# A change to a kernel

A Trainium2 kernel in Tile for eight cores. Each change is traced through the code before it is run; then its result is given, and at the end why.

## The inputs

From the reference program:

~~~python
kernel_name = 'mk_vit_tower_d1_tok_img256_r4_7624f6'
~~~

The reference program's inputs, by name, type and shape, before any split over the cores:

~~~text
x: bfloat16 [4, 64, 64, 64]
L0_tok_conv1_w: bfloat16 [16, 64]
L0_tok_conv1_b: bfloat16 [16]
L0_tok_bn_gamma: bfloat16 [16]
L0_tok_bn_beta: bfloat16 [16]
L0_tok_bn_mean: bfloat16 [16]
L0_tok_bn_var: bfloat16 [16]
L0_tok_conv2_w: bfloat16 [9, 16]
L0_tok_conv2_b: bfloat16 [9]
L0_attn_Wq: bfloat16 [64, 64]
L0_attn_bq: bfloat16 [64]
L0_attn_Wk: bfloat16 [64, 64]
L0_attn_bk: bfloat16 [64]
L0_attn_Wv: bfloat16 [64, 64]
L0_attn_bv: bfloat16 [64]
L0_attn_Wo: bfloat16 [64, 64]
L0_attn_bo: bfloat16 [64]
L0_ffn_gate_w: bfloat16 [64, 8]
L0_ffn_gate_b: bfloat16 [8]
L0_ffn_w1: bfloat16 [8, 64, 256]
L0_ffn_b1: bfloat16 [8, 256]
L0_ffn_w2: bfloat16 [8, 256, 64]
L0_ffn_b2: bfloat16 [8, 64]
~~~

## The kernel

This version passes the check below.

~~~python
import numpy as np
import ml_dtypes
import concourse.bass as bass
import concourse.tile as tile
from concourse import mybir
from concourse.libnrt import PhysicalAddress, logical_to_physical_core_id
from concourse.replica_groups import get_dma_mask_from_physical
F32 = mybir.dt.float32
BF = mybir.dt.bfloat16
AF = mybir.ActivationFunctionType
OP = mybir.AluOpType
AX = mybir.AxisListType
ET = mybir.EngineType
G = [list(range(8))]
BIG = 1.0e20
CAP = 2560
def input_shard_spec():
    return {"x": (("core_a", "core_b"), None, None, None)}
def _route(arm, r):
    me = arm.logical
    p = logical_to_physical_core_id(me - me % 8 + r, arm.node_id_4)
    q = PhysicalAddress.from_phys(p)
    return q.pnc, q.rid, get_dma_mask_from_physical(int(arm) % 128, p)
def _mask_between(arm, src, dst):
    base = arm.logical - arm.logical % 8
    a = logical_to_physical_core_id(base + src, arm.node_id_4)
    b = logical_to_physical_core_id(base + dst, arm.node_id_4)
    return get_dma_mask_from_physical(a, b)
def _consts():
    p = np.arange(128)
    ident = np.eye(128, dtype=np.float32)
    key = (p % 32) * 4 + p // 32
    lt = (key[:, None] < key[None, :]).astype(np.float32)
    bdiag = (p[:, None] // 32 == p[None, :] // 32).astype(np.float32)
    tie = np.zeros((128, 128), np.float32)
    tie[:, 0:8] = 8 - np.arange(8)[None, :]
    tie[0:8, 8:16] = np.eye(8)
    tie[0:8, 16:24] = -BIG * (1 - np.eye(8))
    tie[0, 32] = 1.0
    cen = np.eye(128, dtype=np.float32)
    cen[63, 0:64] -= 1.0
    cen[127, 64:128] -= 1.0
    sel = np.zeros((2, 64, 4, 2, 64), np.float32)
    for e in range(8):
        sel[:, e, e // 2, e % 2, :] = 1.0
    spread = np.zeros((128, 128), np.float32)
    for o in range(17):
        spread[o, o::32] = 1.0
    return np.concatenate([ident, bdiag, spread, tie, lt, cen, sel.reshape(128, 512)], axis=1).astype(ml_dtypes.bfloat16)
def kernel(tc, ins, outs):
    nc = tc.nc
    V, S, T, P = nc.vector, nc.scalar, nc.tensor, nc.gpsimd
    mm = T.matmul
    out = outs[0]
    cst_d = nc.inline_tensor(_consts(), name="cst_d")
    before = (np.arange(8)[None, :] < np.arange(8)[:, None]).astype(np.float32)
    bef_d = nc.inline_tensor(before.astype(ml_dtypes.bfloat16), name="bef_d")
    with (
        tc.sbuf_pool(name="sb", bufs=1) as sb,
        tc.sbuf_pool(name="wk", bufs=2) as wk,
        tc.psum_pool(name="ps", bufs=1) as ps,
    ):
        def t(shape, dt, name):
            return sb.tile(shape, dt, name=name)
        def psS():
            return ps.tile([128, 1024], F32, name="Sx", tag="S", bufs=2)
        def psH(shape=(128, 512), dt=F32):
            return ps.tile(list(shape), dt, name="Hx", tag="H", bufs=2)
        UY = ps.tile([128, 1024], F32, name="UY")
        region = tc.manual_schedule(engines={ET.PE, ET.Activation, ET.DVE, ET.Pool, ET.SP})
        region.__enter__()
        S.preload_act_table_set("natural_log_exp_and_others")
        xin = ins["x"]
        xc = t([64, 4, 2, 512], BF, "xc")
        xcv = xin[0].rearrange("c (q g r) w -> c q g (r w)", q=4, g=2)
        xo = t([128, 18, 64], BF, "xo")
        par = t([32, 14], BF, "par")
        w1T = t([64, 32], BF, "w1T")
        cst = t([128, 1280], BF, "cst")
        V.memset(w1T[:], 0.0)
        V.memset(par[:], 0.0)
        V.memset(par[:, 0:1], 1.0)
        V.memset(par[:, 4:5], 1.0)
        warm = t([128, 512], BF, "warm")
        V.memset(warm[:], 0.0)
        V.memset(xo[0:32, 0:1, :], 0.0)
        V.memset(xo[96:128, 17:18, :], 0.0)
        def col(v):
            return v[:].unsqueeze(1)
        nc.sync.dma_start(out=xc[:, :, 0, :], in_=xcv[:, :, 0, :])
        S.dma_start(out=w1T[:, 0:16], in_=ins["L0_tok_conv1_w"].rearrange("o c -> c o"))
        nc.sync.dma_start(out=xc[:, :, 1, :], in_=xcv[:, :, 1, :])
        S.dma_start(out=cst[:, 0:512], in_=cst_d[:, 0:512])
        for k, nm in enumerate(("bn_var", "bn_gamma", "bn_mean", "conv1_b", "bn_beta")):
            (P if k % 2 else S).dma_start(out=par[0:16, k:k + 1], in_=col(ins["L0_tok_" + nm]))
        S.dma_start(out=par[0:16, 5:14], in_=ins["L0_tok_conv2_w"].rearrange("k o -> o k"))
        P.dma_start(out=par[16:17, 5:14], in_=ins["L0_tok_conv2_b"][:].unsqueeze(0))
        pid = nc.sync.partition_id()
        chan = bass.ds((pid % 2) * 32, 32)
        for q in range(4):
            lo, hi = q * 16 - 1, q * 16 + 17
            a, b = max(lo, 0), min(hi, 64)
            nc.sync.dma_start(
                out=xo[q * 32:q * 32 + 32, a - lo:a - lo + b - a, :],
                in_=xin[0, chan, a:b, :])
        wqkv = t([64, 3, 64], BF, "wqkv")
        bqkv = t([64, 3, 1], BF, "bqkv")
        for k, nm in enumerate("qkv"):
            nc.sync.dma_start(out=wqkv[:, k, :], in_=ins["L0_attn_W" + nm][:, :])
            P.dma_start(out=bqkv[:, k, :], in_=col(ins["L0_attn_b" + nm]))
        wo = t([64, 64], BF, "wo")
        nc.sync.dma_start(out=wo[:], in_=ins["L0_attn_Wo"][:, :])
        bo_bc = t([128, 64], BF, "bo_bc")
        nc.sync.dma_start(out=bo_bc[:], in_=ins["L0_attn_bo"][:].unsqueeze(0).to_broadcast([128, 64]))
        ident = cst[:, 0:128]
        bdiag = cst[:, 128:256]
        tie = cst[:, 384:392]
        nc.sync.dma_start(out=cst[:, 512:1280], in_=cst_d[:, 512:1280])
        lt = cst[:, 512:640]
        cen = cst[:, 640:768]
        sel = cst[:, 768:1280].rearrange("p (k m) -> p k m", k=4)
        gw = t([128, 8], BF, "gw")
        for h in range(2):
            nc.sync.dma_start(out=gw[64 * h:64 * h + 64], in_=ins["L0_ffn_gate_w"][:, :])
        w1 = t([128, 4, 256], BF, "w1")
        w1s = t([128, 4, 256], BF, "w1s")
        w1v = ins["L0_ffn_w1"].rearrange("(k e) d f -> e d k f", e=2)
        b1v = ins["L0_ffn_b1"].rearrange("(k e) f -> e k f", e=2)
        for h in range(2):
            nc.sync.dma_start(out=w1[64 * h:64 * h + 64], in_=w1v[h])
        w2 = t([128, 2, 8, 64], BF, "w2")
        for c in range(2):
            nc.sync.dma_start(out=w2[:, c], in_=ins["L0_ffn_w2"][:, c * 128:c * 128 + 128, :].rearrange("e f d -> f e d"))
        b2p = t([128, 64], BF, "b2p")
        P.memset(b2p[:], 0.0)
        nc.sync.dma_start(out=b2p[0:8, :], in_=ins["L0_ffn_b2"][:, :])
        bef = t([128, 8], BF, "bef")
        nc.sync.dma_start(out=bef[:], in_=bef_d[bass.ds(pid, 1), :].to_broadcast([128, 8]))
        eps = t([128, 1], F32, "eps")
        V.memset(eps[:], 1e-5)
        Yt = t([128, 16, 66], BF, "Yt")
        V.memset(Yt[:, :, 0:1], 0.0)
        V.memset(Yt[:, :, 65:66], 0.0)
        ones = t([128, 128], BF, "ones")
        P.memset(ones[:], 1.0)
        nhalf = t([128, 16], F32, "nhalf")
        V.memset(nhalf[:], -0.5)
        e0 = t([64, 1], F32, "e0")
        xx = t([128, 2, 2, 512], BF, "xx")
        xkv = [xx[:, g, 0, :].rearrange("p (t w) -> p t w", w=64) for g in range(2)]
        for g in range(2):
            V.memset(xkv[g][:, :, 63:64], 1.0)
        wrm = psS()
        for k in range(8):
            mm(wrm[:, (k % 2) * 512:(k % 2) * 512 + 512], warm[:, 0:128], warm[:], start=True, stop=True)
        spf = t([32, 128], F32, "spf")
        V.tensor_copy(spf[:], cst[0:32, 256:384])
        lnp = t([32, 4], F32, "lnp")
        S.activation(lnp[:, 2:3], par[:, 0:1], AF.Ln, bias=eps[0:32])
        S.activation(lnp[:, 3:4], lnp[:, 2:3], AF.Exp, scale=-0.5)
        tb = t([32, 1], F32, "tb")
        V.tensor_sub(tb[:], par[:, 3:4], par[:, 2:3])
        V.tensor_mul(lnp[:, 0:1], lnp[:, 3:4], par[:, 1:2])
        V.scalar_tensor_tensor(lnp[:, 1:2], tb[:], lnp[:, 0:1], par[:, 4:5], op0=OP.mult, op1=OP.add)
        psb = psH()
        mm(psb[:, 0:2], spf[:], lnp[:, 0:2], start=True, stop=True)
        pc2 = psH()
        mm(pc2[:, 0:9], cst[0:32, 256:384], par[:, 5:14], start=True, stop=True)
        sbias = t([128, 2], F32, "sbias")
        V.tensor_copy(sbias[:], psb[:, 0:2])
        c2s = t([128, 9], F32, "c2s")
        V.tensor_copy(c2s[:], pc2[:, 0:9])
        stat = t([128, 9, 128], BF, "stat")
        pconv = psS()
        for g in range(2):
            for q in range(4):
                mm(pconv[q * 32:q * 32 + 32, g * 512:g * 512 + 512], w1T[:], xc[:, q, g, :],
                   start=True, stop=True, tile_position=(0, q * 32))
        for g in range(2):
            S.activation(Yt[:, g * 8:g * 8 + 8, 1:65],
                         pconv[:, g * 512:g * 512 + 512].rearrange("p (r w) -> p r w", w=64),
                         AF.Relu, bias=sbias[:, 1:2], scale=sbias[:, 0:1])
        for i in range(3):
            V.tensor_tensor(stat[:, 3 * i:3 * i + 3, :], c2s[:, 3 * i:3 * i + 3].unsqueeze(2).to_broadcast([128, 3, 128]),
                            bdiag.unsqueeze(1).to_broadcast([128, 3, 128]), op=OP.mult)
        V.tensor_copy(e0[:], cst[0:64, 0:1])
        hps = [UY[:, 0:512], UY[:, 512:1024]]
        hv = [hps[k].rearrange("p (t w) -> p t w", w=64) for k in range(2)]
        TAPS = ((0, 1), (2, 5), (3, 4), (6, 7), (8,))
        wds, prs = {}, {}
        def wd_mm(n):
            g, taps = n // 5, TAPS[n % 5]
            wds[n] = psS()
            for z, k in enumerate(taps):
                j = k % 3
                mm(wds[n][:, z * 512:z * 512 + 512], stat[:, k, :],
                   Yt[:, 8 * g:8 * g + 8, 2 - j:66 - j], start=True, stop=True)
        def xrow(g, k):
            i = k // 3
            return xo[:, i + 8 * g:i + 8 * g + 8, :].rearrange("p r w -> p (r w)")
        def inv_mul(n):
            g, m = n // 5, n % 5
            taps = TAPS[m]
            wd = wds.pop(n)
            pr = wk.tile([128, 2, 8, 64], BF, name="pr", bufs=6)
            prs[n] = pr
            prf = pr[:].rearrange("p z r w -> p z (r w)")
            if m in (0, 2, 3):
                wb = wk.tile([128, 2, 512], BF, name="wb")
                S.activation(wb[:].rearrange("p z f -> p (z f)"), wd[:], AF.Copy)
                if m == 2:
                    P.tensor_tensor(prf[:, 0], xrow(g, taps[0]), wb[:, 0], op=OP.mult)
                    V.tensor_tensor(prf[:, 1], xrow(g, taps[1]), wb[:, 1], op=OP.mult)
                else:
                    V.tensor_tensor(prf, xrow(g, taps[0]).unsqueeze(1).to_broadcast([128, 2, 512]), wb[:], op=OP.mult)
            else:
                for z, k in enumerate(taps):
                    V.tensor_tensor(prf[:, z], xrow(g, k), wd[:, z * 512:z * 512 + 512], op=OP.mult)
        def inv_acc(g, k, pr, start=False, stop=False):
            j = k % 3
            ho = hv[g]
            if j == 1:
                mm(ho, ident, pr, start=start, stop=stop, skip_group_check=True)
            elif j == 0:
                mm(ho[:, :, 1:64], ident, pr[:, :, 0:63], start=start, stop=stop, skip_group_check=True)
            else:
                mm(ho[:, :, 0:63], ident, pr[:, :, 1:64], start=start, stop=stop, skip_group_check=True)
        def inv_step(n):
            g, m = n // 5, n % 5
            inv_mul(n)
            if m == 3:
                V.tensor_tensor(prs[n][:], prs[n][:], prs[n - 3][:], op=OP.add)
            if n + 2 < 10:
                wd_mm(n + 2)
            if m == 2:
                inv_acc(g, 4, prs[n][:, 1], start=True)
            if m == 3:
                inv_acc(g, 2, prs[n - 2][:, 0])
                inv_acc(g, 5, prs[n - 2][:, 1])
            if m == 4:
                inv_acc(g, 3, prs[n - 2][:, 0])
        def inv_end(g):
            inv_acc(g, 6, prs[5 * g + 3][:, 0])
            inv_acc(g, 7, prs[5 * g + 3][:, 1])
            inv_acc(g, 8, prs[5 * g + 4][:, 0], stop=True)
        h0b = t([128, 16, 64], F32, "h0b")
        hsb = t([128, 16, 64], F32, "hsb")
        xcq = t([128, 8, 64], F32, "xcq")
        lnt = {}
        def ln_stats(g):
            st = t([128, 8, 6], F32, f"st{g}")
            for k in range(8):
                V.bn_stats(st[:, k, :], hps[g][:, k * 64:k * 64 + 64])
            ms, d, va, rs, nm, lv = (t([128, 8], F32, f"{x}{g}") for x in ("ms", "dl", "va", "rs", "nm", "lv"))
            V.tensor_sub(d[:], st[:, :, 1], st[:, :, 4])
            V.tensor_add(va[:], st[:, :, 2], st[:, :, 5])
            V.scalar_tensor_tensor(d[:], d[:], 0.25, d[:], op0=OP.mult, op1=OP.mult)
            V.scalar_tensor_tensor(va[:], va[:], 1.0 / 64.0, d[:], op0=OP.mult, op1=OP.add)
            S.activation(lv[:], va[:], AF.Ln, bias=eps[:])
            S.activation(rs[:], lv[:], AF.Exp, scale=-0.5)
            V.tensor_add(ms[:], st[:, :, 1], st[:, :, 4])
            V.scalar_tensor_tensor(xcq[:, 4:8], ms[:, 4:8].unsqueeze(2).to_broadcast([128, 4, 64]), -0.5, hv[g][:, 4:8, :], op0=OP.mult, op1=OP.add)
            V.scalar_tensor_tensor(nm[:], ms[:], -0.5, rs[:], op0=OP.mult, op1=OP.mult)
            V.tensor_tensor(xkv[g][:, 4:8, 0:63], xcq[:, 4:8, 0:63], rs[:, 4:8].unsqueeze(2).to_broadcast([128, 4, 63]), op=OP.mult)
            for k in range(4):
                S.activation(xkv[g][:, k, 0:63], hv[g][:, k, 0:63], AF.Identity, bias=nm[:, k:k + 1], scale=rs[:, k:k + 1])
        def keep_h(g):
            S.activation(hsb[:, 8 * g:8 * g + 8, :], hv[g], AF.Copy)
            P.tensor_tensor(h0b[:, 8 * g:8 * g + 8, :], hsb[:, 8 * g:8 * g + 8, :], bo_bc[:].unsqueeze(1).to_broadcast([128, 8, 64]), op=OP.add)
        qT = t([128, 16, 128], BF, "qT")
        qTv = qT[:].rearrange("p (u h) k -> p h u k", h=2)
        xTv = [xx[:, g, 1, :].rearrange("p (u k) -> p u k", k=128) for g in range(2)]
        def turn(g):
            ptx = psH((128, 1024), BF)
            for u in range(4):
                T.transpose(ptx[:, u * 128:u * 128 + 128], xx[:, g, 0, u * 128:u * 128 + 128], ident)
            V.tensor_copy(xx[:, g, 1, :], ptx[:, 0:512])
        def query(g):
            for h in range(2):
                pq = psH()
                mm(pq[:], aT[64 * h:64 * h + 64, :], xTv[g][64 * h:64 * h + 64], start=True, stop=True)
                o, i = qTv[:, h, 4 * g:4 * g + 4, :], pq[:].rearrange("p (u k) -> p u k", k=128)
                if h:
                    S.activation(o, i, AF.Copy)
                else:
                    V.tensor_copy(o, i)
        xx2 = t([128, 2, 2, 512], BF, "xx2")
        def swap(g):
            with tc.collective(replica_groups=G, shared_outs=[xx2[:, g]], sems=1, stream=f"x{g}") as cc:
                for arm in tc.SwitchCoreId([ET.Pool]):
                    pnc, rid, msk = _route(arm, arm.logical % 8 ^ 1)
                    cc.remote_dma(xx2[:, g], xx[:, g], remote_sem=cc.sems[0], pid=pnc, routing_id=rid, dma_engine_mask=msk)
                cc.wait_inc(cc.sems[0], bin(msk).count("1"), acquire=[xx2[:, g]])
        def XK(s, q):
            return (xx, xx2)[s][:, q // 8, 0, (q % 8) * 64:(q % 8) * 64 + 64]
        def XT(s, u):
            return (xx, xx2)[s][:, u // 4, 1, (u % 4) * 128:(u % 4) * 128 + 128]
        wf = t([64, 3, 64], F32, "wf")
        wkm = t([64, 64], F32, "wkm")
        aT = t([128, 128], BF, "aT")
        wov = t([128, 65], BF, "wov")
        mq = t([128, 2], BF, "mq")
        def weights_qk():
            P.tensor_tensor(wf[:], wqkv[:], wqkv[:, :, 63:64].to_broadcast([64, 3, 64]), op=OP.subtract)
            P.tensor_copy(wkm[:], wf[:, 1, :])
            P.tensor_copy(wf[:, 0, 63:64], bqkv[:, 0, :])
            P.tensor_copy(wkm[:, 63:64], bqkv[:, 1, :])
            P.tensor_copy(wf[:, 2, 63:64], bqkv[:, 2, :])
            pw = psH()
            for h in range(2):
                for c in range(2):
                    mm(pw[64 * h:64 * h + 64, 64 * c:64 * c + 64], wf[:, 0, :], wf[:, 1, :], start=True, stop=True, tile_position=(0, 64 * h))
                mm(pw[64 * h:64 * h + 64, 192:193], wf[:, 0, :], e0[:], start=True, stop=True, tile_position=(0, 64 * h))
                mm(pw[64 * h:64 * h + 64, 193:194], wkm[:], e0[:], start=True, stop=True, tile_position=(0, 64 * h))
            V.tensor_scalar(aT[:], pw[:, 0:128], 0.125, None, op0=OP.mult)
            V.tensor_copy(mq[:], pw[:, 192:194])
        def weights_v():
            pwo = psH((128, 1024), BF)
            T.transpose(pwo[0:64, 0:64], wo[:], ident[0:64, 0:64])
            woT = t([64, 64], F32, "woT")
            V.tensor_copy(woT[:], pwo[0:64, 0:64])
            pv = psH()
            for h in range(2):
                mm(pv[64 * h:64 * h + 64, 0:64], wf[:, 2, :], woT[:], start=True, stop=True, tile_position=(0, 64 * h))
            V.tensor_copy(wov[:, 0:64], pv[:, 0:64])
            V.tensor_copy(wov[0:64, 64:65], cst[0:64, 63:64])
            V.tensor_copy(wov[64:128, 64:65], cst[64:128, 127:128])
        gws = t([128, 8], BF, "gws")
        def weights_ffn():
            for n in range(2):
                pf1 = psH()
                mm(pf1[:], cen, w1[:, 2 * n:2 * n + 2, :], start=True, stop=True)
                V.tensor_copy(w1s[:, 2 * n:2 * n + 2, :], pf1[:].rearrange("p (k f) -> p k f", k=2))
            for h in range(2):
                nc.sync.dma_start(out=w1s[64 * h + 63:64 * h + 64], in_=b1v[h:h + 1])
            pgw = psH()
            mm(pgw[:, 0:8], cen, gw[:], start=True, stop=True)
            V.tensor_copy(gws[0:64], pgw[0:64, 0:8])
            gwh = t([128, 8], BF, "gwh")
            V.tensor_copy(gwh[64:128], pgw[64:128, 0:8])
            V.tensor_tensor(gws[64:128], pgw[64:128, 0:8], gwh[64:128], op=OP.subtract)
            nc.sync.dma_start(out=gws[63:64], in_=ins["L0_ffn_gate_b"][:].unsqueeze(0))
        rmask = t([128, 16], F32, "rmask")
        def row_mask():
            pm = [psH(), psH()]
            for k in range(16):
                h = k % 2
                mm(pm[h][:, (k // 2) * 2:(k // 2) * 2 + 2], XT(0, k // 2)[64 * h:64 * h + 64], mq[64 * h:64 * h + 64, :], start=True, stop=True)
            msk2 = t([128, 16, 2], F32, "msk2")
            for h in range(2):
                V.tensor_scalar(msk2[:].rearrange("p (u h) c -> p h u c", h=2)[:, h],
                                pm[h][:, 0:16].rearrange("p (u c) -> p u c", c=2), 0.0, None, op0=OP.not_equal)
            V.tensor_mul(rmask[:], msk2[:, :, 0], msk2[:, :, 1])
        h1 = t([128, 16, 64], F32, "h1")
        ysc = t([128, 16, 64], F32, "ysc")
        oneh = t([128, 16, 2, 64], BF, "oneh")
        lm = t([128, 16, 8], F32, "lm")
        P.memset(oneh[:], 0.0)
        cum = t([128, 17, 8], F32, "cum")
        P.memset(cum[:, 0, :], 0.0)
        allc = t([128, 8, 8], BF, "allc")
        cnt = t([128, 8], BF, "cnt")
        gate = t([128, 16], F32, "gate")
        def send_counts():
            V.tensor_copy(cnt[:], cum[:, 16, :])
            with tc.collective(replica_groups=G, shared_outs=[allc[:]], sems=1, stream="y") as cc:
                inc = cc.remote_dma_broadcast_einops(allc[:], cnt[:], remote_sem=cc.sems[0], repeat="R p f -> S p R f")
                cc.wait_inc(cc.sems[0], inc, acquire=[allc[:]])
        def keep():
            ex = t([128, 16, 8], F32, "ex")
            S.activation(ex[:], lm[:], AF.Exp)
            sm = t([128, 16], F32, "sm")
            sc = t([128, 16], F32, "sc")
            V.tensor_reduce(sm[:], ex[:], axis=AX.X, op=OP.add)
            V.reciprocal(sc[:], sm[:])
            offs = t([128, 8, 8], BF, "offs")
            V.tensor_tensor(offs[:], allc[:], bef[:].unsqueeze(2).to_broadcast([128, 8, 8]), op=OP.mult)
            pp = psH()
            mm(pp[:, 0:8], lt, cnt[:], start=True, stop=False)
            for r in range(8):
                mm(pp[:, 0:8], ones[:], offs[:, r, :], start=False, stop=(r == 7))
            kp = t([128, 16, 8], F32, "kp")
            V.tensor_tensor(kp[:], cum[:, 1:17, :], pp[:, 0:8].unsqueeze(1).to_broadcast([128, 16, 8]), op=OP.add)
            V.scalar_tensor_tensor(kp[:], kp[:], float(CAP), oneh[:, :, 0, 0:8], op0=OP.is_le, op1=OP.mult)
            V.tensor_reduce(gate[:], kp[:], axis=AX.X, op=OP.add)
            V.tensor_mul(gate[:], gate[:], sc[:])
        blocks = [(0, 2), (2, 4), (6, 4), (10, 4), (14, 2)]
        steps = []
        for b, (t0, nt) in enumerate(blocks):
            kt = 8 // nt
            grp = []
            for s in range(2):
                for u in range(0, 8, kt // 2):
                    grp.append([(s, h, u + k) for k in range(kt // 2) for h in range(2)])
            for n, keys in enumerate(grp):
                steps.append((b, n, len(grp), keys))
        NS = len(steps)
        sts, pts = {}, {}
        UYv = UY[:].rearrange("p (r c) -> p r c", r=2)
        def qk_ops(g):
            b, n, N, keys = steps[g]
            t0, nt = blocks[b]
            w = nt * 128
            st = psS()
            sts[g] = st
            def pair(k2):
                for c in range(2):
                    for h in range(2):
                        s, hh, u = keys[2 * k2 + h]
                        kk = h * (len(keys) // 2) + k2
                        mm(st[64 * c:64 * c + 64, kk * w:kk * w + w], XT(s, u)[64 * h:64 * h + 64, 64 * c:64 * c + 64],
                           qT[64 * h:64 * h + 64, t0:t0 + nt, :], start=True, stop=True, tile_position=(64 * h, 64 * c))
            for k2 in range(len(keys) // 2):
                pair(k2)
        def emit_exp(g):
            pt = wk.tile([128, 1024], BF, name="pt", bufs=6)
            S.activation(pt[:], sts.pop(g)[:], AF.Exp)
            pts[g] = pt
        def emit_pv(g):
            b, n, N, keys = steps[g]
            t0, nt = blocks[b]
            w = nt * 128
            pt = pts.pop(g)
            nk = len(keys)
            for k2 in range(nk // 2):
                for c in range(2):
                    s, h, u = keys[2 * k2 + c]
                    kk = c * (nk // 2) + k2
                    for r in range(2):
                        mm(UYv[64 * c:64 * c + 64, r, 0:w], XK(s, 2 * u + h)[64 * r:64 * r + 64],
                           pt[64 * r:64 * r + 64, kk * w:kk * w + w],
                           start=(n == 0 and k2 == 0), stop=(n == N - 1 and k2 == nk // 2 - 1),
                           tile_position=(64 * r, 64 * c), skip_group_check=True)
        x2b = [t([128, 4, 2, 64], BF, f"x2b{k}") for k in range(2)]
        for o in x2b:
            P.memset(o[:, :, :, 63:64], 1.0)
        clk = {"now": 0.0, "dve": 0.0, "act": 0.0, "pe": 0.0}
        def dv(cost, after=0.0):
            clk["dve"] = max(clk["dve"], clk["now"], after) + cost
            return clk["dve"]
        def pe(cost):
            clk["pe"] = max(clk["pe"], clk["now"]) + cost
            return clk["pe"] + 0.1
        def evac(o, i, cols, fast):
            if fast:
                S.activation(o, i, AF.Copy)
                return clk["pe"] + 0.25 + cols / 1200
            V.tensor_copy(o, i)
            return dv(0.065 + cols / 960, clk["pe"] + 0.1)
        tail = []
        def EE():
            return V if tail else P
        def chain(b):
            t0, nt = blocks[b]
            tl = slice(t0, t0 + nt)
            nn = slice(0, nt)
            N = nt * 128
            uc = wk.tile([128, 2, N], BF, name="uc", tag="uc")
            if tail:
                S.activation(uc[:, 0], UYv[:, 0, 0:N], AF.Copy)
                V.tensor_copy(uc[:, 1], UYv[:, 1, 0:N])
                dv(0.07 + N / 960)
            else:
                V.tensor_copy(uc[:], UYv[:, :, 0:N])
                dv(0.07 + 2 * N / 960, clk["pe"] + 0.1)
            yield clk["dve"] + 0.1, 0.3
            pa = psH()
            pav = pa[:, 0:nt * 65].rearrange("p (t w) -> p t w", w=65)
            for k in range(nt):
                for r in range(2):
                    mm(pav[:, k, :], uc[:, r, k * 128:k * 128 + 128], wov[:], start=(r == 0), stop=(r == 1))
            pe(0.05 + nt * 0.07)
            rz = wk.tile([128, 4], F32, name="rz")
            V.reciprocal(rz[:, nn], pav[:, :, 64])
            V.tensor_mul(rz[:, nn], rz[:, nn], rmask[:, tl])
            V.tensor_tensor(h1[:, tl, :], pav[:, :, 0:64], rz[:, nn].unsqueeze(2).to_broadcast([128, nt, 64]), op=OP.mult)
            V.tensor_tensor(h1[:, tl, :], h1[:, tl, :], h0b[:, tl, :], op=OP.add)
            st = wk.tile([128, 4, 6], F32, name="stb")
            for k in range(nt):
                V.bn_stats(st[:, k, :], h1[:, t0 + k, :])
            mean = wk.tile([128, 4], F32, name="meanb")
            var = wk.tile([128, 4], F32, name="varb")
            d = wk.tile([128, 4], F32, name="db")
            rs = wk.tile([128, 4], F32, name="rsb")
            xc = wk.tile([128, 4, 64], F32, name="xcen")
            EE().tensor_tensor(d[:, nn], st[:, nn, 1], st[:, nn, 4], op=OP.subtract)
            EE().tensor_tensor(var[:, nn], st[:, nn, 2], st[:, nn, 5], op=OP.add)
            EE().tensor_tensor(d[:, nn], d[:, nn], d[:, nn], op=OP.mult)
            EE().tensor_scalar(d[:, nn], d[:, nn], 0.25, 1e-5, op0=OP.mult, op1=OP.add)
            EE().tensor_scalar(var[:, nn], var[:, nn], 1.0 / 64.0, None, op0=OP.mult)
            EE().tensor_tensor(var[:, nn], var[:, nn], d[:, nn], op=OP.add)
            if tail:
                lnv = wk.tile([128, 4], F32, name="lnv")
                S.activation(lnv[:, nn], var[:, nn], AF.Ln)
                S.activation(rs[:, nn], lnv[:, nn], AF.Exp, scale=-0.5)
            else:
                P.tensor_tensor(rs[:, nn], var[:, nn], nhalf[:, nn], op=OP.pow)
            V.tensor_tensor(mean[:, nn], st[:, nn, 1], st[:, nn, 4], op=OP.add)
            V.scalar_tensor_tensor(xc[:, nn], mean[:, nn].unsqueeze(2).to_broadcast([128, nt, 64]), -0.5, h1[:, tl, :], op0=OP.mult, op1=OP.add)
            x2 = x2b[b % 2]
            EE().tensor_tensor(x2[:, nn, 0, 0:63], xc[:, nn, 0:63], rs[:, nn].unsqueeze(2).to_broadcast([128, nt, 63]), op=OP.mult)
            EE().tensor_copy(x2[:, nn, 1, 0:63], x2[:, nn, 0, 0:63])
            dv(0.35 + nt * 0.33, clk["pe"] + 0.1)
            yield clk["dve"] + (0.5 if tail else 2.0 + nt * 0.2), 0.3
            pt = psH((128, 1024), BF)
            for k in range(nt):
                T.transpose(pt[:, k * 128:k * 128 + 128], x2[:, k].rearrange("p a w -> p (a w)"), ident)
            pe(0.05 + nt * 0.07)
            x2T = wk.tile([128, 512], BF, name="x2T", bufs=3)
            yield evac(x2T[:, 0:N], pt[:, 0:N], N, tail) + 0.1, 0.15
            while b > 0 and b - 1 not in gated:
                yield clk["now"] + 0.1, 0.2
            gated.add(b)
            pg = psH()
            pgv = pg[:, 0:nt * 8].rearrange("p (t e) -> p t e", e=8)
            for k in range(nt):
                mm(pgv[:, k, :], x2T[:, k * 128:k * 128 + 128], gws[:], start=True, stop=True)
            pe(nt * 0.04)
            mx = wk.tile([128, 4], F32, name="mx")
            V.tensor_reduce(mx[:, nn], pgv, axis=AX.X, op=OP.max)
            V.tensor_tensor(lm[:, tl], pgv, mx[:, nn].unsqueeze(2).to_broadcast([128, nt, 8]), op=OP.subtract)
            eq = wk.tile([128, 4, 8], F32, name="eq")
            V.scalar_tensor_tensor(eq[:, nn], lm[:, tl], 0.0, tie.unsqueeze(1).to_broadcast([128, nt, 8]), op0=OP.is_equal, op1=OP.mult)
            V.tensor_reduce(mx[:, nn], eq[:, nn], axis=AX.X, op=OP.max)
            V.tensor_tensor(oneh[:, tl, 0, 0:8], eq[:, nn], mx[:, nn].unsqueeze(2).to_broadcast([128, nt, 8]), op=OP.is_equal)
            EE().tensor_copy(oneh[:, tl, 1, 0:8], oneh[:, tl, 0, 0:8])
            dv(0.5 + nt * 0.02, clk["pe"] + 0.1)
            for k in range(t0, t0 + nt):
                EE().tensor_tensor(cum[:, k + 1, :], cum[:, k, :], oneh[:, k, 0, 0:8], op=OP.add)
            if b == len(blocks) - 1:
                send_counts()
            yield clk["dve"] + 0.1, 0.3
            pt = psH((128, 1024), BF)
            for k in range(nt):
                T.transpose(pt[:, k * 128:k * 128 + 128], oneh[:, t0 + k].rearrange("p a w -> p (a w)"), ident)
            pe(0.05 + nt * 0.07)
            ohT = wk.tile([128, 512], BF, name="ohT", bufs=3)
            yield evac(ohT[:, 0:N], pt[:, 0:N], N, tail) + 0.1, 0.25, 2
            xm = wk.tile([128, 4, 512], BF, name="xm", bufs=3)
            for k2 in range(2):
                oh = [psH(), psH()]
                for c in range(2):
                    for h in range(2):
                        mm(oh[h][64 * c:64 * c + 64, 0:N], sel[64 * h:64 * h + 64, 2 * k2 + h, 64 * c:64 * c + 64], ohT[64 * h:64 * h + 64, 0:N],
                           start=True, stop=True, tile_position=(64 * h, 64 * c))
                pe(N / 1950)
                for h in range(2):
                    V.tensor_tensor(xm[:, 2 * k2 + h, 0:N], x2T[:, 0:N], oh[h][:, 0:N], op=OP.mult)
                    dv(0.065 + N / 960, clk["pe"] + 0.1)
                yield clk["dve"] - (0.5 if k2 == 0 else 0.0), 0.27 if k2 == 0 else N / 975, 2 if k2 == 0 else 1
            hs = wk.tile([128, 2, 512], BF, name="hs", bufs=3)
            for f in range(2):
                ph = psH()
                for k in range(4):
                    mm(ph[:, 0:N], w1s[:, k, f * 128:f * 128 + 128], xm[:, k, 0:N], start=(k == 0), stop=(k == 3))
                    if k == 1:
                        pe(N / 975)
                        hold.add(b)
                        yield clk["now"], N / 975
                        hold.discard(b)
                pe(N / 975)
                if tail:
                    S.activation(hs[:, f, 0:N], ph[:, 0:N], AF.Relu)
                else:
                    V.tensor_scalar(hs[:, f, 0:N], ph[:, 0:N], 0.0, None, op0=OP.max)
                    dv(0.065 + N / 960, clk["pe"] + 0.1)
                yield clk["now"] if f == 0 else clk["dve"] + 0.1, N / 975 if f == 0 else 0.53
            ym = wk.tile([128, 4, 8, 64], BF, name="ym", bufs=3)
            for q in range(nt):
                py = psH()
                for f in range(2):
                    mm(py[:], hs[:, f, q * 128:q * 128 + 128], w2[:, f], start=(f == 0), stop=(f == 1))
                pe(0.53)
                V.tensor_tensor(ym[:, q], py[:].rearrange("p (e d) -> p e d", e=8), oneh[:, t0 + q, 0, 0:8].unsqueeze(2).to_broadcast([128, 8, 64]), op=OP.mult)
                dv(0.6, clk["pe"] + 0.1)
                EE().tensor_tensor(ym[:, q, 0:4], ym[:, q, 0:4], ym[:, q, 4:8], op=OP.add)
                EE().tensor_tensor(ym[:, q, 0:2], ym[:, q, 0:2], ym[:, q, 2:4], op=OP.add)
                EE().tensor_tensor(ym[:, q, 0], ym[:, q, 0], ym[:, q, 1], op=OP.add)
                if q < nt - 1:
                    yield clk["dve"] - 0.65, 0.53
            yield clk["dve"] + (0.2 if tail else 0.9), 0.15
            pb = psH()
            for q in range(nt):
                mm(pb[:, q * 64:q * 64 + 64], ohT[:, q * 128:q * 128 + 128], b2p[:], start=True, stop=True)
            pe(0.15)
            V.tensor_tensor(ysc[:, tl, :], ym[:, nn, 0, :], pb[:, 0:nt * 64].rearrange("p (t w) -> p t w", w=64), op=OP.add)
            dv(0.065 + nt * 0.067)
        chains = []
        gated = set()
        hold = set()
        def pump(lead, budget, switch):
            on = False
            for c in sorted(chains, key=lambda c: (c[0] in gated, c[0])):
                while True:
                    if hold - {c[0]} and c[4] > 1:
                        break
                    extra = 0.0 if on else switch
                    if c[2] > clk["now"] + lead or max(clk["pe"], clk["now"]) + c[3] + extra > clk["now"] + budget:
                        break
                    clk["pe"] = max(clk["pe"], clk["now"]) + extra
                    on = on or c[3] > 0
                    try:
                        r = next(c[1])
                        c[2], c[3], c[4] = r[0], r[1], r[2] if len(r) > 2 else 1
                    except StopIteration:
                        chains.remove(c)
                        break
        def start(b):
            gen = chain(b)
            r = next(gen)
            chains.append([b, gen, r[0], r[1], 1])
        STEP = 0.93
        first1 = min(g for g in range(NS) if steps[g][3][0][2] >= 4)
        wd_mm(0)
        wd_mm(1)
        for n in range(5):
            inv_step(n)
        inv_step(5)
        inv_end(0)
        weights_qk()
        ln_stats(0)
        inv_step(6)
        inv_step(7)
        turn(0)
        query(0)
        inv_step(8)
        qk_ops(0)
        emit_exp(0)
        inv_step(9)
        qk_ops(1)
        emit_exp(1)
        inv_end(1)
        ln_stats(1)
        for g in range(2, first1):
            qk_ops(g)
            emit_exp(g)
        turn(1)
        query(1)
        keep_h(0)
        keep_h(1)
        weights_v()
        row_mask()
        if True:
            held = []
            for g in range(NS):
                b, n, N, keys = steps[g]
                clk["now"] = g * STEP
                if g + 1 < NS:
                    if g + 1 >= first1:
                        qk_ops(g + 1)
                        emit_exp(g + 1)
                    pe(0.3)
                if g == first1 - 1:
                    swap(0)
                    swap(1)
                if g == first1 + 1:
                    weights_ffn()
                if g > 0:
                    held.append(g - 1)
                if not (b > 0 and 1 <= n <= 2) and g >= first1:
                    for p in held:
                        emit_pv(p)
                        pe(0.27)
                    held = []
                if n == 0 and b > 0:
                    start(b - 1)
                pump(0.6, 1.5, 0.22)
            emit_pv(NS - 1)
            clk["now"] = NS * STEP
            pe(0.2)
            tail.append(1)
            start(len(blocks) - 1)
            while chains:
                pump(0.0, 0.8, 0.1)
                clk["now"] += 0.1
        region.__exit__(None, None, None)
        ob = t([128, 16, 64], BF, "ob")
        keep()
        V.tensor_tensor(ysc[:], ysc[:], gate[:].unsqueeze(2).to_broadcast([128, 16, 64]), op=OP.mult)
        V.tensor_tensor(ob[:], ysc[:], h1[:], op=OP.add)
        every = t([128, 8, 1024], BF, "every")
        obf = ob[:].rearrange("p t w -> p (t w)")
        with tc.collective(replica_groups=G, shared_outs=[every[:]], sems=1, stream="z") as cc:
            for arm in tc.SwitchCoreId([ET.Pool]):
                r = arm.logical % 8
                if r:
                    pnc, rid, msk = _route(arm, 0)
                    cc.remote_dma(every[:, r, :], obf, remote_sem=cc.sems[0], pid=pnc, routing_id=rid, dma_engine_mask=msk)
                else:
                    cc.wait_entry_barrier(synchronizes=[every[:]])
                    cc.wait_inc(cc.sems[0], sum(bin(_mask_between(arm, k, 0)).count("1") for k in range(1, 8)), acquire=[every[:]])
        ov = out.rearrange("b (h c q r) w -> q c (b h) (r w)", h=2, c=32, q=4)
        with tc.If(nc.partition_id() == 0):
            for r in range(8):
                eng = nc.sync if r % 2 else nc.scalar
                eng.dma_start(out=ov[:, :, r], in_=every[:, r, :] if r else obf)
~~~

## The check

Each version is built for the chip and then run in the instruction-level simulator with its race detector on. The run must end, and the outputs must be finite and agree with the reference within bounds. A version can fail by a data race, a semaphore race, a deadlock, NaN or inf, wrong values, a read of memory that it has not written, or a refusal by the build. The simulator fills memory that was never written with NaN and refuses most reads of bytes that still belong to an earlier tile. Tile gives a tile its slot at its first write; tiles of one tag take their slots in the order in which the code first writes them, while other ready work may be reordered; a deadlock over slots is found when the kernel is built.

## Change 1, to the kernel above

~~~diff
--- before.py
+++ after.py
@@ -151,7 +151,7 @@
         for g in range(2):
             V.memset(xkv[g][:, :, 63:64], 1.0)
         wrm = psS()
-        for k in range(8):
+        for k in range(16):
             mm(wrm[:, (k % 2) * 512:(k % 2) * 512 + 512], warm[:, 0:128], warm[:], start=True, stop=True)
         spf = t([32, 128], F32, "spf")
         V.tensor_copy(spf[:], cst[0:32, 256:384])
@@ -186,11 +186,13 @@
         V.tensor_copy(e0[:], cst[0:64, 0:1])
         hps = [UY[:, 0:512], UY[:, 512:1024]]
         hv = [hps[k].rearrange("p (t w) -> p t w", w=64) for k in range(2)]
-        TAPS = ((0, 1), (2, 5), (3, 4), (6, 7), (8,))
+        TAPS = ((0, 1), (2,), (3, 4), (5,), (6, 7), (8,))
         wds, prs = {}, {}
         def wd_mm(n):
-            g, taps = n // 5, TAPS[n % 5]
-            wds[n] = psS()
+            if n >= 12:
+                return
+            g, taps = n // 6, TAPS[n % 6]
+            wds[n] = psS() if len(taps) == 2 else psH()
             for z, k in enumerate(taps):
                 j = k % 3
                 mm(wds[n][:, z * 512:z * 512 + 512], stat[:, k, :],
@@ -199,25 +201,28 @@
             i = k // 3
             return xo[:, i + 8 * g:i + 8 * g + 8, :].rearrange("p r w -> p (r w)")
         def inv_mul(n):
-            g, m = n // 5, n % 5
+            g, m = n // 6, n % 6
             taps = TAPS[m]
             wd = wds.pop(n)
             pr = wk.tile([128, 2, 8, 64], BF, name="pr", bufs=6)
             prs[n] = pr
             prf = pr[:].rearrange("p z r w -> p z (r w)")
-            if m in (0, 2, 3):
-                wb = wk.tile([128, 2, 512], BF, name="wb")
-                S.activation(wb[:].rearrange("p z f -> p (z f)"), wd[:], AF.Copy)
-                if m == 2:
-                    P.tensor_tensor(prf[:, 0], xrow(g, taps[0]), wb[:, 0], op=OP.mult)
-                    V.tensor_tensor(prf[:, 1], xrow(g, taps[1]), wb[:, 1], op=OP.mult)
-                else:
-                    V.tensor_tensor(prf, xrow(g, taps[0]).unsqueeze(1).to_broadcast([128, 2, 512]), wb[:], op=OP.mult)
+            if len(taps) == 1:
+                V.tensor_tensor(prf[:, 0], xrow(g, taps[0]), wd[:], op=OP.mult)
+                return
+            wb = wk.tile([128, 2, 512], BF, name="wb", bufs=3)
+            S.activation(wb[:].rearrange("p z f -> p (z f)"), wd[:], AF.Copy)
+            if m == 2:
+                P.tensor_tensor(prf[:, 0], xrow(g, taps[0]), wb[:, 0], op=OP.mult)
+                V.tensor_tensor(prf[:, 1], xrow(g, taps[1]), wb[:, 1], op=OP.mult)
             else:
-                for z, k in enumerate(taps):
-                    V.tensor_tensor(prf[:, z], xrow(g, k), wd[:, z * 512:z * 512 + 512], op=OP.mult)
-        def inv_acc(g, k, pr, start=False, stop=False):
+                V.tensor_tensor(prf, xrow(g, taps[0]).unsqueeze(1).to_broadcast([128, 2, 512]), wb[:], op=OP.mult)
+            if m == 4:
+                V.tensor_tensor(pr[:], pr[:], prs[n - 4][:], op=OP.add)
+        def inv_acc(g, k, start=False, stop=False):
             j = k % 3
+            m = [m for m in range(6) if k in TAPS[m]][0]
+            pr = prs[6 * g + m][:, TAPS[m].index(k)]
             ho = hv[g]
             if j == 1:
                 mm(ho, ident, pr, start=start, stop=stop, skip_group_check=True)
@@ -226,23 +231,23 @@
             else:
                 mm(ho[:, :, 0:63], ident, pr[:, :, 1:64], start=start, stop=stop, skip_group_check=True)
         def inv_step(n):
-            g, m = n // 5, n % 5
+            g, m = n // 6, n % 6
             inv_mul(n)
+            wd_mm(n + 4)
+            if m == 0 and g == 1:
+                inv_acc(0, 8, stop=True)
+            if m == 2:
+                inv_acc(g, 2, start=True)
             if m == 3:
-                V.tensor_tensor(prs[n][:], prs[n][:], prs[n - 3][:], op=OP.add)
-            if n + 2 < 10:
-                wd_mm(n + 2)
-            if m == 2:
-                inv_acc(g, 4, prs[n][:, 1], start=True)
-            if m == 3:
-                inv_acc(g, 2, prs[n - 2][:, 0])
-                inv_acc(g, 5, prs[n - 2][:, 1])
+                inv_acc(g, 4)
             if m == 4:
-                inv_acc(g, 3, prs[n - 2][:, 0])
-        def inv_end(g):
-            inv_acc(g, 6, prs[5 * g + 3][:, 0])
-            inv_acc(g, 7, prs[5 * g + 3][:, 1])
-            inv_acc(g, 8, prs[5 * g + 4][:, 0], stop=True)
+                inv_acc(g, 5)
+                inv_acc(g, 3)
+            if m == 5:
+                inv_acc(g, 6)
+                inv_acc(g, 7)
+                if g == 1:
+                    inv_acc(1, 8, stop=True)
         h0b = t([128, 16, 64], F32, "h0b")
         hsb = t([128, 16, 64], F32, "hsb")
         xcq = t([128, 8, 64], F32, "xcq")
@@ -306,7 +311,7 @@
             P.tensor_copy(wf[:, 0, 63:64], bqkv[:, 0, :])
             P.tensor_copy(wkm[:, 63:64], bqkv[:, 1, :])
             P.tensor_copy(wf[:, 2, 63:64], bqkv[:, 2, :])
-            pw = psH()
+            pw = hps[1]
             for h in range(2):
                 for c in range(2):
                     mm(pw[64 * h:64 * h + 64, 64 * c:64 * c + 64], wf[:, 0, :], wf[:, 1, :], start=True, stop=True, tile_position=(0, 64 * h))
@@ -611,25 +616,25 @@
             chains.append([b, gen, r[0], r[1], 1])
         STEP = 0.93
         first1 = min(g for g in range(NS) if steps[g][3][0][2] >= 4)
-        wd_mm(0)
-        wd_mm(1)
-        for n in range(5):
+        first1 = min(g for g in range(NS) if steps[g][3][0][2] >= 4)
+        for n in range(4):
+            wd_mm(n)
+        for n in range(7):
             inv_step(n)
-        inv_step(5)
-        inv_end(0)
-        weights_qk()
+            if n == 3:
+                weights_qk()
         ln_stats(0)
-        inv_step(6)
         inv_step(7)
+        inv_step(8)
+        inv_step(9)
         turn(0)
         query(0)
-        inv_step(8)
+        inv_step(10)
         qk_ops(0)
         emit_exp(0)
-        inv_step(9)
+        inv_step(11)
         qk_ops(1)
         emit_exp(1)
-        inv_end(1)
         ln_stats(1)
         for g in range(2, first1):
             qk_ops(g)
~~~

### Trace

**1. Hunks in order.**
- Warm-up loop: 16 matmuls into `wrm` (tag S) instead of 8.
- `TAPS`: six entries per half, with taps 2, 5 and 8 alone. `wd_mm` takes tag S for a pair and tag H for a single, and returns for n >= 12.
- `inv_mul`: singles multiply straight from PSUM, pairs go through `wb` (bufs 3), and m == 4 adds `prs[n - 4]`.
- `inv_acc`: finds its own `pr` by tap number.
- `inv_step`: prefetch distance 4, new accumulation order, opening with tap 2. `inv_end` is gone.
- `weights_qk`: `pw` becomes `hps[1]`, that is `UY[:, 512:1024]`.
- Driver: four `wd_mm` up front, steps 0 to 6 with `weights_qk` after step 3, then 7, 8, 9, `turn(0)`, `query(0)`, 10, 11.

**2. Warm-up.** k % 2 still chooses the two 512-column halves of one S tile. Each matmul has `start=True, stop=True` and nobody reads `wrm`. Only time changes.

**3. PSUM space.** S is 2 x 2 banks, H is 2 x 1 and UY is 2, so all eight banks are used as before. A single needs 512 fp32 = 2048 bytes, one H bank. `wds[n][:, z * 512:...]` with z = 0 stays inside it.

**4. Slots of the `wd` tiles.** Even n are pairs (m = 0, 2, 4) and odd n are singles, so n and n+4 share a tag.
- Before the steps, wd0 and wd2 take S after `wrm` and `pconv`; wd1 and wd3 take H after `psb` and `pc2`, whose readers (`sbias`, `c2s`, the two Relu) come earlier in the code.
- Step 0: `inv_mul(0)` reads wd0 through the ACT copy, then `wd_mm(4)` takes that slot.
- Step 1: wd1 is read, then wd5 takes H. Step 3: wd3 is read, then wd7.
- Step 7: wd7 is read, then wd11. Step 8 asks for n = 12 and returns.

Every request follows the reader that frees its slot, so no cycle arises here.

**5. `weights_qk` after step 3.** H then holds wd5 and wd7, both unread, so a `psH()` there would wait on VectorE work placed behind its own reader. `pw = hps[1]` avoids that tag. Are those bytes free? Half 1 opens at step 8, and half 0's open sum lies in columns 0 to 511, the other bank. The `start=True` of these matmuls clears bits over its own 2 KiB bank only, so half 0 keeps its partial sum. `aT` and `mq` read `pw` on VectorE before step 8; UY is one tile, so Tile orders the later matmul after those reads. `e0`, `wqkv` and `bqkv` are written above, and `wf`, `wkm`, `aT` and `mq` are allocated before the driver. All four groups of matmuls sit at row tile 0, with column tiles on disjoint quadrants.

**6. Opening with tap 2.** j = 2, so the `start=True` matmul writes only `ho[:, :, 0:63]`. Column 63 of each row is left alone: never written in bank 0, and in bank 1 some of those columns (63 and 127) hold old `pw` values. Does that leak? The Trainium skill's PSUM page states that `first_mm` clears the bits of the whole bank over the written quadrants, and that a later matmul overwrites where the bit is clear. Output spans 128 partitions, so all four quadrants clear. The next matmul is tap 4 (step 3), j = 1, on the full `ho`: columns 0 to 62 add and column 63 is overwritten. Old values and NaN do not survive.

**7. Are all nine taps summed once?** For half g:
- m = 2: tap 2 from `prs[6g+1]` index 0.
- m = 3: tap 4, `prs[6g+2]` index 1.
- m = 4: tap 5 from `prs[6g+3]`, tap 3 from `prs[6g+2]` index 0.
- m = 5: taps 6 and 7 from `prs[6g+4]`, which m = 4 has summed with `prs[n - 4]` = `prs[6g]`, taps 0 and 1.
- Tap 8 from `prs[6g+5]`: at step 6 for g = 0, inside step 11 for g = 1.

Taps 0 and 6 share j = 0, taps 1 and 7 share j = 1, so the added products shift alike. Nine taps, each once. `ln_stats(0)` follows step 6 and `ln_stats(1)` follows step 11.

**8. `pr` slots (6).** Tile n finds a free slot once the tiles up to n - 6 have had their last read. `prs[0]` was last read at step 4, `prs[1]` at step 2, `prs[2]` and `prs[3]` at step 4, `prs[4]` at step 5, `prs[5]` at step 6. Tiles 6 to 11 come later in each case: tile 11 is written at step 11, after the step 6 read. Tile 10 adds `prs[6]`, in another slot. A single fills only index 0, and `TAPS[m].index(k)` gives 0 for it; the whole-tile add touches only pairs. No unwritten half is read.

**9. Operands of `inv_mul`.** A single multiplies `xrow` [128, 512] in SBUF by `wd[:]` [128, 512] in PSUM: one PSUM tensor input on VectorE, output in SBUF. GpSimd reads `wb`, not PSUM. Pairs (0,1), (3,4) and (6,7) each have one i = k // 3, so the broadcast of `xrow(g, taps[0])` is right. `wb` grows by 2 KiB per partition.

**10. H across `turn(0)` and `query(0)`.** After step 9, wd9 is read but wd11 still waits for step 11. So `ptx`, `pq` (h = 0) and `pq` (h = 1) pass through one slot in sequence. Would a strict alternation hand `pq` the slot of wd11 and lock VectorE, whose copy of `pq` precedes `inv_mul(11)`? Slots come from a free pool at first write: `ptx` is copied out before `pq`, and the first `pq` before the second, so the freed slot serves each. The chain code already leans on this: `ph` stays live over a yield while `hold` blocks only steps needing two H tiles. The suspicion does not hold.

**11. S before attention.** wd8 is read at step 8 and wd10 at step 10, before `qk_ops(0)`. `query(0)` needs `aT`, written after step 3. ScalarE and VectorE reach each reader in code order, with no wait on later work.

**12. Names.** No call to `inv_end` remains, every `inv_acc` call uses the new signature, and the doubled `first1` line repeats a value.

**13. Weighing.** No fault was found. The riskiest new accesses are the partial-width opening matmul, closed by whole-bank clearing plus the full-width `inv_acc(g, 4)`, and the H tag with wd11 live, closed by the free pool and the copy of `ptx` ahead of `pq`. The version is expected to pass, with the residual doubt on a slot cycle in step 10.

Verdict before the run: it passes the check (chance of passing: 82 in 100).

### Result

The version passed the check.

## Why change 1 passed

A near version deadlocked:

~~~text
concourse.bass_interp.DeadlockException: Deadlock detected!
Tile Hx_294 (needed by I-295, InstMatmult from kernel.py::317) is waiting for a slot of tag 'H' of pool 'ps' (bufs=2); all of that tag's slots are held by Hx_273, Hx_286.
If the tiles on a line above must be live at the same time, raise bufs= for their tag or give some of them another tag.
Core 0, ins I-296, InstMatmult from kernel.py::317 deadlocked waiting for instruction I-295, InstMatmult from kernel.py::317 to start in instruction I-296
Core 0, ins I-297, InstMatmult from kernel.py::318 deadlocked waiting for instruction I-296, InstMatmult from kernel.py::317 to start in instruction I-297
[cut]
~~~

From that version to this one:

~~~diff
--- before.py
+++ after.py
@@ -312,5 +312,5 @@
             P.tensor_copy(wkm[:, 63:64], bqkv[:, 1, :])
             P.tensor_copy(wf[:, 2, 63:64], bqkv[:, 2, :])
-            pw = psH()
+            pw = hps[1]
             for h in range(2):
                 for c in range(2):
@@ -627,6 +627,6 @@
         inv_step(7)
         inv_step(8)
+        inv_step(9)
         turn(0)
-        inv_step(9)
         query(0)
         inv_step(10)
~~~

Tag H has two slots, and the change keeps single-tap tiles in them several steps ahead. When `weights_qk()` runs after step 3, `wd_mm(5)` (issued in step 1) and `wd_mm(7)` (issued in step 3) fill both, and their readers are in steps 5 and 7. `pw = hps[1]` keeps the product out of H: it uses the second UY bank, which half 1 opens only at step 8, after `aT` and `mq` are copied out.

The near version has `pw = psH()`. Its message names a matmul needing `Hx_294` at the statement `mm(pw[...` in `weights_qk`, with the slots held by `Hx_273` and `Hx_286`, likely tiles 5 and 7. VectorE would have to copy `pw` into `aT` before it reaches `inv_mul(5)`, so no slot is freed.

The second line matters too. With `turn(0)` ahead of `inv_step(9)`, tiles 9 and 11 hold both slots, and the copy of `ptx` precedes `inv_mul(9)`. That would be a second cycle (not run alone). `inv_step(9)` first leaves only tile 11 live, so `ptx` and each `pq` pass through the other slot. The rule, shown by the message and the code: a tile cannot take a slot whose only releasing read stands behind the tile's own reader on one queue that `tc.manual_schedule` keeps in the written order, as here.

On a chip. No chip run of this version is shown, and a pass in the simulator leaves that open.

The trace in hindsight. The forecast was right. Steps 5 and 10 decided it: step 5 counted tiles 5 and 7 as holding H when `weights_qk` runs, which agrees with the two holders in the message, and step 10 found tile 11 as the only live one across `turn(0)` and `query(0)`. The pass settles the closing doubt about a slot cycle in step 10, and agrees with step 6 on column 63 in the simulator. Step 10 did not say that the place of `inv_step(9)` before `turn(0)` is what leaves a slot; its count uses it.

To carry over. When a prefetch distance grows on a PSUM tag with two slots, list at each new request which tiles of the tag are still unread, and check that the read which frees a slot does not stand behind the new tile's own reader on the same engine.
